# A change to a kernel

A Trainium2 kernel in raw Bass. Each change is traced through the code before it is run; then its result is given, and at the end why.

## The kernel

This version passes the check below. Parts that the changes do not touch are left out, as marked.

~~~python
from contextlib import ExitStack
import numpy as np
import concourse.bass as bass
from concourse import mybir
F32 = mybir.dt.float32
BF16 = mybir.dt.bfloat16
I32 = mybir.dt.int32
U32 = mybir.dt.uint32
ALU = mybir.AluOpType
ACT = mybir.ActivationFunctionType
AX = mybir.AxisListType
P = 128
B = 8
T = 256
D = 128
NT = B * T // P
TILES = 4
# ... lines 18 to 20 left out
HALVES = T // P
# ... lines 22 to 63 left out
        last = v.tensor_scalar(dst[:, j, :], tiles_of(g.x, t, j), g.moments[:, n, 0:1].rearrange("p n o -> p (n o)"),
                               g.rstd[:, n], ALU.subtract, ALU.mult)
# ... lines 66 to 68 left out
        last = v.bn_stats(g.x_stats[:, bass.ds(t * TILES + j, 1), :].rearrange("p n s -> p (n s)"), tiles_of(g.x, t, j))
    return last
def layer0_attention(nc, g, w):
    HEAD, CODES = 8, 2
    SCALE = HEAD ** -0.5
    with ExitStack() as ctx:
        sb = lambda n, s, d=F32: ctx.enter_context(nc.sbuf_tensor("a0_" + n, s, d))
        ps = lambda n, s, d=F32: ctx.enter_context(nc.psum_tensor("a0_" + n, s, d))
# ... lines 77 to 96 left out
        ps_o = ps("ps_o", [P, TILES, D])
# ... lines 98 to 197 left out
        def _(a):
# ... lines 199 to 203 left out
            def turn(t, is_last):
# ... lines 205 to 207 left out
                for c in range(CODES):
                    for s in range(SEQS):
                        i = c * SEQS + s
                        last = a.activation(key_exp[:, c, s * T:(s + 1) * T], ps_k[:, c, s * T:(s + 1) * T], ACT.Exp,
                                            bias=key_max[:, i:i + 1])
# ... lines 213 to 220 left out
def layer0_mlstm(nc, g, w):
    NH, HD = 4, 32
# ... lines 223 to 225 left out
    UNITS = B
    ROWS = UNITS * NH
# ... lines 228 to 230 left out
    with ExitStack() as ctx:
        sb = lambda n, s, d=F32: ctx.enter_context(nc.sbuf_tensor("x0_" + n, s, d))
        ps = lambda n, s, d=F32: ctx.enter_context(nc.psum_tensor("x0_" + n, s, d))
# ... lines 234 to 253 left out
        ps_o = ps("ps_o", [P, 512])
# ... lines 255 to 266 left out
        squared, summed, rms_ready, rms_applied = sem("squared"), sem("summed"), sem("rms_ready"), sem("rms_applied")
# ... lines 268 to 391 left out
        def _(pe):
# ... lines 393 to 423 left out
            def scores(n):
                for pair in range(NH // 2):
                    if n >= 1:
                        pe.wait_ge(weighted, 2 * (n - 1) + pair + 1)
                    for half, part, at, queries in ((0, slice(0, T), 0, T), (1, slice(T, WIDE), P, P)):
                        for h in (2 * pair, 2 * pair + 1):
                            rows = slice(HD * h, HD * (h + 1))
# ... lines 431 to 470 left out
        def _(a):
            a.wait_ge(g.loaded["L0_xattn"], 16)
            for k in range(PIECES):
                rows = slice(k * ROWS, (k + 1) * ROWS)
# ... lines 475 to 495 left out
            for n in range(UNITS):
                a.wait_ge(masked, n + 1)
                for h in range(NH):
                    for half, part in enumerate((slice(0, T), slice(T, WIDE))):
                        last = a.activation(decay[:, n % 2, h, part], decay[:, n % 2, h, part], ACT.Exp,
                                            bias=all_cols[:, n * HALVES + half, 0, h:h + 1])
# ... lines 502 to 505 left out
def layer0_ternary_ffn(nc, g, w):
# ... lines 507 to 509 left out
    with ExitStack() as ctx:
        sb = lambda n, s, d=F32: ctx.enter_context(nc.sbuf_tensor("f0_" + n, s, d))
        ps = lambda n, s, d=F32: ctx.enter_context(nc.psum_tensor("f0_" + n, s, d))
# ... lines 513 to 522 left out
        ps_o = ps("ps_o", [P, TILES, D])
# ... lines 524 to 644 left out
        def _(a):
# ... lines 646 to 655 left out
            for t in range(TURNS):
                if t >= 2:
                    a.wait_ge(out_made, t - 1)
                for c in range(CHUNKS):
                    a.wait_ge(hT_made, t * CHUNKS + c + 1)
                    a.activation(hT[:, t % 2, c, :], ps_h[:, c, :], ACT.Identity, scale=w["ln_w"][:, c:c + 1],
                                 bias=w["ln_b"][:, c:c + 1]).then_inc(hT_ready, 1)
def layer1_state_space(nc, g, w):
    S = 64
    PAD = T + 2
    BIAS_K, BIAS_AT = 96, 32
    with ExitStack() as ctx:
        sb = lambda n, s, d=F32: ctx.enter_context(nc.sbuf_tensor("a1_" + n, s, d))
        ps = lambda n, s, d=F32: ctx.enter_context(nc.psum_tensor("a1_" + n, s, d))
        sem = lambda n: g.semaphore(nc, ctx, "a1_" + n)
# ... lines 671 to 675 left out
        bias_rows, ones_rows, b_rest = sb("bias_rows", [BIAS_K, D], BF16), sb("ones_rows", [BIAS_K, P], BF16), sb("b_rest", [1, 2, D])
# ... lines 677 to 681 left out
        ps_o = ps("ps_o", [P, TILES, D])
# ... lines 683 to 697 left out
        def _(v):
# ... lines 699 to 719 left out
            v.tensor_copy(bias_rows[2 * BIAS_AT:2 * BIAS_AT + 1, :], b_rest[:, 0, :]).then_inc(bias_made, 1)
# ... lines 721 to 735 left out
            def add(t):
                v.wait_ge(out_made, t + 1)
                v.tensor_tensor(tiles_of(g.x, t), tiles_of(g.x, t), ps_o[:, :, :], ALU.add).then_inc(added, 1)
# ... lines 739 to 815 left out
        def _(a):
            a.wait_ge(g.loaded["L1_attn"], 16)
            a.wait_ge(moments_ready, 1)
            a.activation(rstd[:, :], moments[:, :, 1], ACT.Sqrt, bias=g.eps).then_inc(root_ready, 1)
# ... lines 820 to 822 left out
            def shift_tokens(t):
                a.wait_ge(xT_made, t + 1)
                a.activation(xnT[:, :], ps_t[:, :], ACT.Identity, scale=w["norm_w"], bias=w["norm_b"]).then_inc(xnT_ready, 1)
            def copy_projections(t):
                a.wait_ge(xz_made, t + 1)
                a.wait_ge(conv_ready, t)
                a.activation(proj[:, :, 1:T + 1], ps_x[:, :].rearrange("p (s t) -> p s t", s=SEQS), ACT.Identity,
                             bias=w["in_b"][:, 0:1]).then_inc(proj_ready, 1)
                a.activation(zT[:, :], ps_z[:, :], ACT.Identity, bias=w["in_b"][:, 1:2]).then_inc(zT_ready, 1)
            step = Chain(a, act_steps)
            def turn(t, is_last):
# ... lines 834 to 838 left out
                a.activation(soft[:, :], absolute[:, :], ACT.Ln, bias=1.0).then_inc(soft_ready, 1)
# ... lines 840 to 842 left out
                a.activation(decay[:, :], soft[:, :], ACT.Exp, scale=rate[:, 1:2], bias=rate[:, 2:3]).then_inc(decay_ready, 1)
                a.wait_ge(gates_made, t + 1)
                a.activation(gate_b[:, :], ps_b[0:S, :], ACT.Tanh, bias=w["b_b"])
                a.activation(gate_c[:, :], ps_dtc[S:2 * S, :], ACT.Tanh, bias=w["c_b"]).then_inc(tanh_ready, 1)
                a.wait_ge(conv_ready, t + 1)
                a.activation(conv[:, t % 2, :, :], conv[:, t % 2, :, :], ACT.Tanh, bias=w["conv_b"]).then_inc(conv_tanh, 1)
# ... lines 849 to 854 left out
def attention16(nc, g, w, name, tag, scale, from_x, causal, values_from_x=False, tail=None):
    NH, HD = 16, 8
# ... lines 857 to 859 left out
    STACK = STEP * HD
    MAX_ROW = len(PRODUCTS)
    V1 = 32
    WIDE = T + P if causal else 2 * T
    PAIRS = NH // 2
    UNITS = B
# ... lines 866 to 871 left out
    RINGS, HELD, KEPT = 4, 4, 4
    STACK_DMAS = 2 * len(PRODUCTS) + 1
    with ExitStack() as ctx:
        sb = lambda n, s, d=F32: ctx.enter_context(nc.sbuf_tensor(tag + n, s, d))
        ps = lambda n, s, d=F32: ctx.enter_context(nc.psum_tensor(tag + n, s, d))
        sem = lambda n: g.semaphore(nc, ctx, tag + n)
# ... lines 878 to 896 left out
        ps_o, ps_p = ps("ps_o", [P, 512]), ps("ps_p", [P, 512])
# ... lines 898 to 975 left out
        def _(pool):
# ... lines 977 to 983 left out
            def split_in_three(u, which):
                part = lambda k: pieces[:, which, k, :]
# ... lines 986 to 992 left out
                pool.tensor_tensor(part(2), left, part(1), ALU.subtract).then_inc(split, 1)
# ... lines 994 to 1007 left out
        def _(v):
# ... lines 1009 to 1030 left out
            def split_maxima(u):
                rows, left = ps_p[0:NH, 0:T], max_rest[:, u % 2, :]
                part = lambda k: max_pieces[:, u % 2, k, :]
# ... lines 1034 to 1037 left out
                v.tensor_tensor(left, rows, part(0), ALU.subtract).then_inc(maxima_taken, 1)
                v.wait_ge(maxima_taken, u + 1)
                step(v.tensor_copy(part(1), left))
                v.tensor_tensor(part(2), left, part(1), ALU.subtract).then_inc(max_split, 1)
# ... lines 1042 to 1074 left out
            else:
                v.tensor_copy(ident16[:, :], g.ident).then_inc(const_ready, 1)
# ... lines 1077 to 1102 left out
        def _(pe):
# ... lines 1104 to 1110 left out
            def take_sum_bank(kind, of):
                n = sum_uses.index((kind, of))
                if n >= 1:
                    before, which = sum_uses[n - 1]
                    pe.wait_ge(divided if before == "back" else sums_ready, which + 1)
# ... lines 1116 to 1163 left out
            def hide(banks, u, kind):
                if causal:
                    for part in range(2):
                        for i in range(2):
                            rows = slice(STACK * i, STACK * (i + 1))
# ... lines 1169 to 1268 left out
        def _(a):
            a.wait_ge(g.loaded[name], 16)
            def take_tokens(u):
# ... lines 1272 to 1274 left out
                a.activation(xnT[:, :], ps_p[:, 0:T], ACT.Copy).then_inc(tokens_taken, 1)
# ... lines 1276 to 1281 left out
            def take_values(u):
# ... lines 1283 to 1287 left out
                a.activation(v_ones[:, u % KEPT, :, :, 0:HD].rearrange("p j h d -> p (j h) d"),
                             ps_p[:, 0:T].rearrange("p (n d) -> p n d", d=HD), ACT.Copy).then_inc(v_taken, 1)
            def take_probs(r):
# ... lines 1291 to 1293 left out
                a.activation(probs[:, r % HELD, :, :], ps_z[:, :, 0:WIDE], ACT.Exp, scale=scale).then_inc(exped, 1)
            def take_sums(n):
# ... lines 1296 to 1298 left out
                a.activation(sumsT[:, n % 2, :], ps_o[:, 0:T], ACT.Copy).then_inc(sums_ready, 1)
            def take_mixed(u):
                a.wait_ge(mixT_made, u + 1)
                a.activation(mixT[:, u, :], ps_p[:, 0:T], ACT.Copy).then_inc(mix_taken, 1)
# ... lines 1303 to 1336 left out
def layer3_latent_attention(nc, g, w):
    with ExitStack() as ctx:
        sb = lambda n, s, d=F32: ctx.enter_context(nc.sbuf_tensor("a3_" + n, s, d))
        sem = lambda n: g.semaphore(nc, ctx, "a3_" + n)
# ... lines 1341 to 1372 left out
def layer2_attention(nc, g, w):
    SCALE = D ** -0.5
    WIDE = T + P
    with ExitStack() as ctx:
        sb = lambda n, s, d=F32: ctx.enter_context(nc.sbuf_tensor("a2_" + n, s, d))
        ps = lambda n, s, d=F32: ctx.enter_context(nc.psum_tensor("a2_" + n, s, d))
        sem = lambda n: g.semaphore(nc, ctx, "a2_" + n)
# ... lines 1380 to 1382 left out
        minus_max, sums, inverse = sb("minus_max", [P, TILES]), sb("sums", [P, TILES]), sb("inverse", [P, TILES])
# ... lines 1384 to 1470 left out
        def _(a):
            def copy_tokens(t):
                a.wait_ge(xT_made, t + 1)
                a.activation(xnT[:, :], ps_t[:, :], ACT.Copy).then_inc(xnT_ready, 1)
            def turn(t, is_last):
                a.wait_ge(qkv_made, t + 1)
                a.activation(qk[:, :, :], ps_qk[:, :, :], ACT.Copy).then_inc(qk_ready, 1)
# ... lines 1478 to 1480 left out
                for j in range(TILES):
                    n = (j % HALVES + 1) * P
                    last = a.activation(probs[:, j, 0:n], ps_s[:, j, 0:n], ACT.Exp, scale=SCALE,
                                        bias=minus_max[:, j:j + 1], accum_out=sums[:, j:j + 1])
                last.then_inc(exped, 1)
                a.wait_ge(pT_made, t + 1)
                a.activation(probsT[:, :, :], ps_pT[:, :, 0:WIDE], ACT.Copy).then_inc(pT_ready, 1)
# ... lines 1488 to 1495 left out
        last = v.max(top[:, j, :], probs[:, j, 0:E])
# ... lines 1497 to 1500 left out
        last = v.match_replace(rest[:, j, :], top[:, j, :], probs[:, j, :], -2.0)
# ... lines 1502 to 1505 left out
def layer2_experts(nc, g, w):
# ... lines 1507 to 1509 left out
    with ExitStack() as ctx:
        sb = lambda n, s, d=F32: ctx.enter_context(nc.sbuf_tensor("f2_" + n, s, d))
        ps = lambda n, s, d=F32: ctx.enter_context(nc.psum_tensor("f2_" + n, s, d))
        sem = lambda n: g.semaphore(nc, ctx, "f2_" + n)
# ... lines 1514 to 1528 left out
        def _(v):
            v.memset(probs[:, :, E:E + 6], -1.0).then_inc(padded, 1)
            v.wait_ge(padded, 1)
            def turn(t, is_last):
# ... lines 1533 to 1535 left out
                v.tensor_tensor(probs[:, :, 0:E], ps_r[:, :, :], per_token(peak), ALU.subtract).then_inc(shifted, 1)
# ... lines 1537 to 1541 left out
                v.sem_inc(chosen_ready, 1)
# ... lines 1543 to 1615 left out
        def _(a):
            a.wait_ge(g.loaded["L2_ffn"], 16)
            def copy_tokens(t):
                a.wait_ge(xT_made, t + 1)
                a.wait_ge(up_made, t * CHUNKS)
                a.activation(xnT[:, :], ps_t[:, :], ACT.Copy).then_inc(xnT_ready, 1)
            def turn(t, is_last):
                for i in range(CHUNKS):
                    a.wait_ge(up_made, t * CHUNKS + i + 1)
                    a.wait_ge(down_made, t * ITEMS + max(i // CH - 1, 0))
                    a.activation(hT[:, i % 4, :], ps_h[:, i % 2, :], ACT.Gelu, bias=w["b1"][:, i:i + 1]).then_inc(gelu_ready, 1)
# ... lines 1627 to 1629 left out
                    if i == 12:
                        a.wait_ge(chosenT_made, t + 1)
                        a.activation(chosenT[:, :], ps_t[0:E, :], ACT.Copy).then_inc(chosenT_ready, 1)
# ... lines 1633 to 1638 left out
def layer3_block(nc, g, w):
# ... lines 1640 to 1642 left out
    UNITS = B
# ... lines 1644 to 1647 left out
    with ExitStack() as ctx:
        sb = lambda n, s, d=F32: ctx.enter_context(nc.sbuf_tensor("x3_" + n, s, d))
        ps = lambda n, s, d=F32: ctx.enter_context(nc.psum_tensor("x3_" + n, s, d))
        sem = lambda n: g.semaphore(nc, ctx, "x3_" + n)
# ... lines 1652 to 1657 left out
        minus_max, sums, inverse = (sb(n, [P, UNITS * HALVES]) for n in ("minus_max", "sums", "inverse"))
# ... lines 1659 to 1688 left out
        def _(pool):
# ... lines 1690 to 1693 left out
            def invert(n):
                u = ITEMS[n][1]
                pool.wait_ge(var_ready, measured.index(n) + 1)
# ... lines 1697 to 1714 left out
        def _(v):
# ... lines 1716 to 1772 left out
            def layer_norm(n):
                kind, u = ITEMS[n]
                part = tokens[:, tiles(u), :]
                v.wait_ge(rstd_ready, measured.index(n) + 1)
# ... lines 1777 to 1784 left out
                else:
                    step(last)
                    v.tensor_tensor(g.x[:, tiles(u), :], g.x[:, tiles(u), :], part, ALU.add).then_inc(x_added, 1)
# ... lines 1788 to 1818 left out
        def _(pe):
# ... lines 1820 to 1871 left out
            def wait_for_sums_bank(n):
                i = z_uses.index(n)
                if i >= 1:
                    before = z_uses[i - 1]
                    if mlp_at(before) is not None:
                        pe.wait_ge(y_added, mlp_no[before] + 1)
                    else:
                        pe.wait_ge(attended, att_no[before] + 1)
# ... lines 1880 to 1924 left out
        def _(a):
            def take_tokens(n):
# ... lines 1927 to 1929 left out
                a.activation(tokensT[:, n % 2, :], ps_t[:, 0:T], ACT.Copy).then_inc(tT_ready, 1)
            def take_projections(n):
# ... lines 1932 to 1935 left out
                a.activation(qk[:, i % 2, :, :].rearrange("p i t -> p (i t)"), ps_a[:, :], ACT.Copy).then_inc(qk_ready, 1)
                if i >= KEPT:
                    a.wait_ge(z_made, i - KEPT + 1)
                a.activation(values[:, i % KEPT, :, :].rearrange("p j d -> p (j d)"), ps_v[:, 0:T], ACT.Copy).then_inc(v_ready, 1)
            def exponentials(n):
                i, u = att_no[n], ITEMS[n][1]
                a.wait_ge(max_ready, i + 1)
                for half in range(HALVES):
                    j = u * HALVES + half
                    last = a.activation(scores[:, i % 2, half, :], scores[:, i % 2, half, :], ACT.Exp, scale=SCALE,
                                        bias=minus_max[:, j:j + 1], accum_out=sums[:, j:j + 1])
                last.then_inc(exped, 1)
            def take_probs(n):
# ... lines 1949 to 1952 left out
                if ITEMS[n][0] == SELF:
                    a.activation(probsT[:, i % 2, 0:T], ps_p[:, 0:T], ACT.Copy)
                    a.activation(probsT[:, i % 2, T + P:2 * T], ps_p[:, T + P:2 * T], ACT.Copy).then_inc(pT_ready, 1)
                else:
                    a.activation(probsT[:, i % 2, :], ps_p[:, :], ACT.Copy).then_inc(pT_ready, 1)
# ... lines 1958 to 1967 left out
TREES, FAN, DEPTH = 4, 4, 5
NODES = (FAN ** (DEPTH + 1) - 1) // (FAN - 1)
DENSE = 4
ABOVE = [(FAN ** d - 1) // (FAN - 1) for d in range(DEPTH + 1)]
WIDTHS = [TREES * FAN ** (d + 1) for d in range(DENSE)]
ROW = 2 * FAN * D + FAN
def layer1_trees(nc, g, w):
    Q = HALVES * TREES
    UNITS = B
    CHUNKS = [max(n // P, 1) for n in WIDTHS]
    ROWS = [min(n, P) for n in WIDTHS]
    ALL = sum(CHUNKS)
# ... lines 1980 to 1985 stand in the diff
        ps = lambda n, s, d=F32: ctx.enter_context(nc.psum_tensor("f1_" + n, s, d))
        sem = lambda n: g.semaphore(nc, ctx, "f1_" + n)
        xn, xnT = sb("xn", [P, KEPT, HALVES, D]), sb("xnT", [P, T])
        act = [sb("act%d" % d, [P, 2, Q, FAN ** d, FAN]) for d in range(DENSE)]
        here = [sb("here%d" % d, [P, Q, FAN ** d]) for d in range(1, DENSE)]
        low_act = sb("low_act", [P, 2, Q, FAN])
        value, rank_of = sb("value", [P, Q, FAN]), sb("rank_of", [P, Q, FAN])
# ... lines 1993 to 2001 stand in the diff
            sem(n) for n in ("xn_ready", "xT_made", "xnT_ready", "in_made", "act_ready", "masked", "mT_made", "mT_ready",
                             "index_ready", "dots_ready", "low_ready", "scaled", "dense_summed", "summed", "dense_added",
                             "stats_taken", "steps"))
        added = [sem(f"added{low}") for low in range(LOW)]
        gathered = g.gathered
        may_gather, bias_ready = sem("may_gather"), sem("bias_ready")
        block = ctx.enter_context(nc.Block())
        spread = lambda a, n: a.rearrange("p (q o) -> p q o", o=1).broadcast_to([P, Q, n])
        level_at = [2 * 512 + sum(WIDTHS[:d]) for d in range(DENSE - 1)] + [0]
        ps_flat = ps_in[:, :, :].rearrange("p b n -> p (b n)")
        chunks = [(d, ROWS[d], c * P) for d in (3, 2, 1, 0) for c in range(CHUNKS[d])]
        order_at = {}
        for h in STEPS:
            for low, u in ((0, h), (1, h - 1)):
                for j in range(HALVES):
                    if 0 <= u < UNITS:
                        order_at[low, u, j] = len(order_at)
        pointed = {}
        for h in range(-2, UNITS):
            for j in range(HALVES):
                if h >= 0:
                    pointed[1, h, j] = len(pointed)
            if h + 2 < UNITS:
                pointed[0, h + 2, 0] = len(pointed)
# ... lines 2026 to 2053 stand in the diff
            def descend(values, u, q=slice(0, Q), first=False):
                n = q.stop - q.start
                at = node[:, u % 2, q]
                to_children = peak[:, q].rearrange("p (q o) -> p q o", o=1).broadcast_to([P, n, FAN])
                ranks = w["ranks"].rearrange("p (q f) -> p q f", f=FAN)[:, 0:n, :]
                step(v.tensor_reduce(peak[:, q], values, AX.X, ALU.max))
                step(v.tensor_tensor(rank_of[:, q, :], values, to_children, ALU.is_equal))
                step(v.tensor_tensor(rank_of[:, q, :], rank_of[:, q, :], ranks, ALU.mult))
                if first:
                    v.memset(at, float(FAN))
                else:
                    v.tensor_scalar(at, at, float(FAN), float(FAN), ALU.mult, ALU.add)
                step(v.tensor_reduce(peak[:, q], rank_of[:, q, :], AX.X, ALU.max))
                return v.tensor_tensor(at, at, peak[:, q], ALU.subtract)
            def prepare(u):
                for j in range(HALVES):
                    n = u * HALVES + j
                    last = v.tensor_scalar(xn[:, u % KEPT, j, :], g.x[:, n, :], g.moments[:, n, 0:1], g.rstd[:, n:n + 1],
                                           ALU.subtract, ALU.mult)
                last.then_inc(xn_ready, 1)
            def split_bias():
                whole = w["bias"][0:3, 0:sum(WIDTHS)]
                v.memset(ones_rows[:, :], 1.0)
# ... lines 2077 to 2085 stand in the diff
                v.tensor_copy(bias_rows[:, :], bias_left[:, :]).then_inc(bias_ready, 1)
            def point(low, u, q):
                first = w["first_row"][:, low * TILES * TREES + q.start:low * TILES * TREES + q.stop]
                v.tensor_tensor(index[:, u % 2, low, q], node[:, u % 2, q], first, ALU.add).then_inc(index_ready, 1)
            def descend_dense(u):
                v.wait_ge(act_ready, (u + 1) * HALVES)
                of = lambda d: act[d][:, u % 2, :, :, :]
                step(descend(of(0)[:, :, 0, :], u, first=True))
                for d in range(1, DENSE):
                    above = here[d - 2][:, :, :] if d > 1 else None
                    step(v.tensor_tensor(value[:, :, :], rank_of[:, :, :], spread(peak[:, :], FAN), ALU.is_equal))
                    if d == 1:
                        step(v.tensor_copy(here[0][:, :, :], value[:, :, :]))
                    else:
                        n = FAN ** (d - 1)
                        for j in range(HALVES):
                            q = trees_of(j)
                            last = v.tensor_tensor(
                                here[d - 1][:, q, :].rearrange("p q (c f) -> p q c f", f=FAN),
                                above[:, q, :].rearrange("p q (c o) -> p q c o", o=1).broadcast_to([P, TREES, n, FAN]),
                                value[:, q, :].rearrange("p q (o f) -> p q o f", o=1).broadcast_to([P, TREES, n, FAN]), ALU.mult)
                        step(last)
                    m = FAN ** d
                    step(v.tensor_tensor(of(d), of(d),
                                         here[d - 1][:, :, :].rearrange("p q (c o) -> p q c o", o=1).broadcast_to([P, Q, m, FAN]),
                                         ALU.mult))
                    last = v.tensor_reduce(value[:, :, :], of(d).rearrange("p q c f -> p q f c"), AX.X, ALU.add)
                    if d == DENSE - 1:
                        last.then_inc(masked, 1)
                        v.wait_ge(masked, u + 1)
                    else:
                        step(last)
# ... lines 2118 to 2132 stand in the diff
                step(descend(low_act[:, u % 2, q, :], u, q))
                point(1, u, q)
            def add_dense(u):
                v.wait_ge(dense_summed, (u + 1) * HALVES)
                v.tensor_tensor(g.x[:, tiles_in(u), :], g.x[:, tiles_in(u), :], ps_d[:, 0:HALVES, :], ALU.add).then_inc(dense_added, 1)
            def add_low(low, u):
                v.wait_ge(summed, order_at[low, u, HALVES - 1] + 1)
                v.wait_ge(dense_added, u + 1)
                if low > 0:
                    v.wait_ge(added[0], u + 1)
                v.tensor_tensor(g.x[:, tiles_in(u), :], g.x[:, tiles_in(u), :], ps_o[:, low, 0:HALVES, :], ALU.add)\
                    .then_inc(added[low], 1)
            def finish(u):
# ... lines 2146 to 2158 left out
            for h in STEPS:
                here_now, before, ahead = h < UNITS, 0 <= h - 1, h + 3 < UNITS
# ... lines 2161 to 2185 left out
        def _(pe):
# ... lines 2187 to 2194 left out
            def project(u, j):
# ... lines 2196 to 2201 left out
                parts = ((0, 512), (512, 512), (1024, sum(WIDTHS[:3])))
# ... lines 2203 to 2205 left out
                for at, n in parts:
                    last = pe.matmul(ps_flat[:, at:at + n], ones_rows[:, :], bias_rows[:, at:at + n], start=False, stop=True)
                last.then_inc(in_made, 1)
            def turn_masked(u, j):
# ... lines 2210 to 2214 left out
                for i, (d, k, at) in enumerate(chunks):
                    last = pe.transpose(ps_flat[0:k, i * P:(i + 1) * P], flat_act(d, u, j)[:, at:at + k], g.ident)
# ... lines 2217 to 2219 left out
                if u > 0 and j == 0:
                    pe.wait_ge(dense_added, u)
                for i, (d, k, at) in enumerate(chunks):
                    last = pe.matmul(ps_d[:, j, :], maskedT[0:k, i, :], w["out"][0:k, i * P:(i + 1) * P],
                                     start=i == 0, stop=i == ALL - 1)
                last.then_inc(dense_summed, 1)
            def sum_low(low, u, j):
                pe.wait_ge(scaled, order_at[low, u, j] + 1)
                if u > 0 and j == 0:
# ... lines 2229 to 2235 stand in the diff
                transpose_x(u)
                for j in range(HALVES):
                    project(u, j)
            transpose_x(2)
            for j in range(HALVES):
                turn_masked(0, j)
                sum_dense(0, j)
            for j in range(HALVES):
                project(2, j)
            for h in STEPS:
                here_now, before, ahead, next_too = h < UNITS, 0 <= h - 1, h + 3 < UNITS, h + 1 < UNITS
# ... lines 2247 to 2261 left out
                if before:
# ... lines 2263 to 2265 left out
                if before:
                    sum_low(1, h - 1, 1)
        @block.scalar
        def _(a):
            def take_xT(u):
# ... lines 2271 to 2273 left out
                a.activation(xnT[:, :], ps_t[:, 0:T], ACT.Copy).then_inc(xnT_ready, 1)
            def activate(u, j):
                a.wait_ge(in_made, u * HALVES + j + 1)
                for d in range(DENSE):
                    last = a.activation(flat_act(d, u, j), ps_flat[:, level_at[d]:level_at[d] + WIDTHS[d]], ACT.Gelu)
                last.then_inc(act_ready, 1)
            def take_masked(u, j):
                a.wait_ge(mT_made, u * HALVES + j + 1)
                a.wait_ge(dense_summed, u * HALVES + j)
                full = CHUNKS[3] + CHUNKS[2]
                a.activation(maskedT[:, 0:full, :].rearrange("p c n -> p (c n)"), ps_flat[:, 0:full * P], ACT.Copy)
                for i in range(full, ALL):
                    k = chunks[i][1]
                    last = a.activation(maskedT[0:k, i, :], ps_flat[0:k, i * P:(i + 1) * P], ACT.Copy)
                last.then_inc(mT_ready, 1)
            def gelu_low(low, u, j):
                part = low_act[:, u % 2, trees_of(j), :]
                a.wait_ge(dots_ready, order_at[low, u, j] + 1)
                a.activation(part, part, ACT.Gelu).then_inc(low_ready, 1)
            def scale_rows(low, u, j):
# ... lines 2294 to 2300 stand in the diff
                take_xT(u)
                for j in range(HALVES):
                    activate(u, j)
            take_xT(2)
            for j in range(HALVES):
                take_masked(0, j)
            for j in range(HALVES):
                activate(2, j)
            for h in STEPS:
                here_now, before, ahead, next_too = h < UNITS, 0 <= h - 1, h + 3 < UNITS, h + 1 < UNITS
# ... lines 2311 to 2322 left out
                if before:
# ... lines 2324 to 2332 left out
def layer3_rotary(nc, g, w, hid, hid_stats):
    NH, PLAIN, HD, LATENTS = 16, 32, 64, 16
    PAIRS = NH // 2
    WIDE = T + P
    UNITS = B
    ALL = UNITS * PAIRS
    SIDE = 4
    MAX_ROW = LATENTS
# ... lines 2341 to 2343 left out
    RINGS, HELD = 3, 4
    with ExitStack() as ctx:
        sb = lambda n, s, d=F32: ctx.enter_context(nc.sbuf_tensor("r3_" + n, s, d))
        ps = lambda n, s, d=F32: ctx.enter_context(nc.psum_tensor("r3_" + n, s, d))
        sem = lambda n: g.semaphore(nc, ctx, "r3_" + n)
# ... lines 2349 to 2360 left out
        ps_o, ps_b, ps_p = ps("ps_o", [P, 512]), ps("ps_b", [P, 512]), ps("ps_p", [P, 2, 512])
# ... lines 2362 to 2371 left out
        back_made, inverted, mixT_made, y_made, back_taken, summed = (
            sem(n) for n in ("back_made", "inverted", "mixT_made", "y_made", "back_taken", "summed"))
# ... lines 2374 to 2393 left out
        place = lambda kind, of: projection_at[kind, of] % 2
# ... lines 2395 to 2400 left out
        def _(sp):
            for u in range(UNITS):
                sp.wait_ge(rows_copied, u + 1)
                for of_pair in range(2):
                    row = MAX_ROW + HD * of_pair
# ... lines 2406 to 2408 left out
        def _(pool):
# ... lines 2410 to 2418 left out
            for slot in slots:
                u = unit_at(slot)
                if u is not None:
                    for n in range(u * HALVES, (u + 1) * HALVES):
                        pool.tensor_scalar(hid[:, n, :], g.x[:, n, :], g.moments[:, n, 0:1], column(g.rstd, n),
                                           ALU.subtract, ALU.mult).then_inc(hid_started, 1)
# ... lines 2425 to 2430 left out
                if r is not None:
                    pool.wait_ge(taken("queries", r), projection_at["queries", r] // 2 + 1)
                    part, dst = q_swapped[:, r % 2, :], queries[:, r // PAIRS % RINGS, r % PAIRS, :]
                    step(pool.tensor_tensor(part, part, w["sin_q"], ALU.mult))
                    pool.tensor_tensor(dst, dst, part, ALU.add).then_inc(queries_turned, 1)
                u = y_in(slot - BEHIND - 1)
                if u is not None:
                    of = slice(u * HALVES, (u + 1) * HALVES)
                    pool.wait_ge(hid_ready, u + 1)
                    pool.tensor_tensor(g.x[:, of, :], g.x[:, of, :], hid[:, of, :], ALU.add).then_inc(summed, 1)
            pool.wait_ge(summed, UNITS)
        @block.vector
        def _(v):
# ... lines 2444 to 2499 left out
            def add_attention(u):
# ... lines 2501 to 2506 left out
                v.sem_inc(hid_ready, 1)
# ... lines 2508 to 2530 left out
        def _(pe):
            pe.wait_ge(g.loaded["L3_ffn"], 16)
            for j in range(4):
                rows = slice(PLAIN * j, PLAIN * (j + 1))
# ... lines 2535 to 2540 left out
            for c in range(4):
                rows = slice(HD * (c % 2), HD * (c % 2 + 1))
# ... lines 2543 to 2578 left out
            def score(r):
# ... lines 2580 to 2584 left out
                for out, q, n in ((slice(0, P), 0, P), (slice(P, WIDE), P, T)):
                    for i in range(2):
                        rows = slice(HD * i, HD * (i + 1))
                        pe.matmul(ps_s[:, i, out], queries[rows, u % RINGS, p, q:q + P], keys[rows, u % RINGS, 0:n],
                                  start=q == 0, stop=False)
            def shift(r):
# ... lines 2591 to 2595 left out
                for out, k, q in ((slice(0, T), 0, 0), (slice(T, WIDE), P, P)):
                    for i in range(2):
                        rows = slice(HD * i, HD * (i + 1))
                        pe.matmul(ps_z[:, i, out], keys[rows, u % RINGS, k:k + P], queries[rows, u % RINGS, p, q:T],
                                  start=q == 0, stop=False)
            def hide(banks, kind):
                for part in range(2):
                    at, skip, n = PARTS[kind][part]
                    for i in range(2):
                        rows = slice(HD * i, HD * (i + 1))
# ... lines 2606 to 2675 left out
        def _(a):
# ... lines 2677 to 2693 left out
            def take_rows(u):
# ... lines 2695 to 2697 left out
                a.activation(max_rows[:, u % 2, :], ps_b[0:NH, 0:T], ACT.Copy).then_inc(back_taken, 1)
                a.wait_ge(back_taken, back_at["maxima", u] + 1)
                a.sem_inc(rows_copied, 1)
# ... lines 2701 to 2705 left out
            def take_sums(n):
# ... lines 2707 to 2709 left out
                a.activation(sumsT[:, n % 2, :], ps_o[:, 0:T], ACT.Copy).then_inc(sums_ready, 1)
            def take_mixed(u):
# ... lines 2712 to 2714 left out
                a.activation(mixedT[:, :, :, :].rearrange("p j c n -> p (j c n)"), ps_b[:, :], ACT.Copy).then_inc(back_taken, 1)
# ... lines 2716 to 2729 left out
def layer3_routed(nc, g, w, hid, hid_stats):
    E, HIDDEN, CHUNKS = 8, 64, 5
    ALL = E * HIDDEN
    WIDTH = (E + 1) * HIDDEN
    with ExitStack() as ctx:
        sb = lambda n, s, d=F32: ctx.enter_context(nc.sbuf_tensor("e3_" + n, s, d))
        ps = lambda n, s, d=F32: ctx.enter_context(nc.psum_tensor("e3_" + n, s, d))
        sem = lambda n: g.semaphore(nc, ctx, "e3_" + n)
# ... lines 2738 to 2776 left out
        def _(v):
# ... lines 2778 to 2794 left out
            v.tensor_tensor(odds[:, :, 0:E], ps_router, per_token(peak), ALU.subtract).then_inc(odds_shifted, 1)
# ... lines 2796 to 2830 left out
        def _(pe):
# ... lines 2832 to 2856 left out
            def down(n):
# ... lines 2858 to 2861 left out
                for c in range(CHUNKS):
                    rows = min(P, WIDTH - c * P)
                    last = pe.transpose(ps_t[0:rows, c // 4, c % 4 * P:(c % 4 + 1) * P], hidden[:, n % 2, c * P:c * P + rows], g.ident)
                last.then_inc(hT_made, 1)
            def sum_experts(n):
# ... lines 2867 to 2870 left out
                for c in range(CHUNKS):
                    rows = min(P, WIDTH - c * P)
# ... lines 2873 to 2883 left out
        def _(a):
            for t in range(TURNS):
                a.wait_ge(xT_made, t + 1)
                a.activation(featuresT[:, t * TILES:(t + 1) * TILES, :].rearrange("p n d -> p (n d)"), ps_t[:, t % 2, :], ACT.Copy,
                             scale=w["ln2"]).then_inc(xT_ready, 1)
# ... lines 2889 to 2899 left out
            def take_hidden(n):
# ... lines 2901 to 2904 left out
                a.activation(hiddenT[0:HIDDEN, 4, :], ps_t[0:HIDDEN, 1, 0:P], ACT.Copy).then_inc(hT_ready, 1)
# ... lines 2906 to 2924 left out
def layouts(a):
    f = np.float32
    col = lambda x: np.asarray(x).reshape(-1, P).T
    row = lambda x: np.broadcast_to(np.asarray(x).reshape(1, -1), (P, np.asarray(x).size))
# ... lines 2929 to 3027 left out
    for d in (3, 2, 1, 0):
        m = level(w_out, d)
        for c in range(0, len(m), P):
            part = np.zeros((P, D), f)
# ... lines 3032 to 3086 left out
def arrays_of(inputs, names):
# ... lines 3088 to 3092 left out
    ctx = a["ctx_1024"].reshape(NT, P, D)
    arrays["ctx"] = np.ascontiguousarray(ctx)
    arrays["ctxT"] = np.ascontiguousarray(ctx.reshape(NT * P, D).T)
    arrays["tree_table"] = np.ascontiguousarray(np.concatenate([
        a["L1_ffn_W_in"].reshape(TREES * NODES, FAN * D), a["L1_ffn_W_out"].T.reshape(TREES * NODES, FAN * D),
        a["L1_ffn_b_in"].reshape(TREES * NODES, FAN)], axis=1))
# ... lines 3099 to 3107 left out
class Shared:
    def __init__(self):
        self.semaphores = []
    def semaphore(self, nc, ctx, name):
        s = ctx.enter_context(nc.semaphore(name))
        self.semaphores.append(s)
        return s
def build(nc, dram, where, out, names):
    with ExitStack() as ctx:
# ... lines 3117 to 3123 stand in the diff
        width = lambda name: dram["w_" + name].shape[1]
        slots = [ctx.enter_context(nc.sbuf_tensor(f"weights{k}", [P, max(map(width, names[k::2]), default=1)], F32))
                 for k in range(2)]
        shared_sb = ctx.enter_context(nc.sbuf_tensor("shared_sb", [P, width("shared")], F32))
        for name, parts in where.items():
            tiles[name] = shared_sb if name == "shared" else slots[names.index(name) % 2]
            g.loaded[name] = ctx.enter_context(nc.semaphore("loaded_" + name))
            weights[name] = {k: tiles[name][0:r, c:c + n] for k, (r, c, n) in parts.items()}
        g.ident, g.head_blocks, g.seq_starts = (weights["shared"][k] for k in ("ident", "head_blocks", "seq_starts"))
# ... lines 3133 to 3136 left out
        g.tree_table = dram["tree_table"]
        g.mask_qk, g.mask_kq = dram["mask_qk"], dram["mask_kq"]
        g.ctx = ctx.enter_context(nc.sbuf_tensor("ctx_tokens", [P, NT, D], F32))
        g.ctxT = ctx.enter_context(nc.sbuf_tensor("ctx_features", [P, NT * P], F32))
        g.loaded["context"] = ctx.enter_context(nc.semaphore("loaded_context"))
# ... lines 3142 to 3179 left out
~~~

## The check

Each version is built for the chip and then run in the instruction-level simulator with its race detector on. The run must end, and the outputs must be finite and agree with the reference within bounds. A version can fail by a data race, a semaphore race, a deadlock, NaN or inf, wrong values, a read of memory that it has not written, or a refusal by the build. The simulator fills memory that was never written with NaN and refuses most reads of bytes that still belong to an earlier tile.

## Change 1, to the kernel above

~~~diff
--- before.py
+++ after.py
@@ -1980,6 +1980,7 @@
     LOW = DEPTH + 1 - DENSE
     OUT = FAN * D
     KEPT = 5
+    PLACES = 5
     STEPS = range(UNITS + 1)
     with ExitStack() as ctx:
         sb = lambda n, s, d=F32: ctx.enter_context(nc.sbuf_tensor("f1_" + n, s, d))
@@ -1993,9 +1994,11 @@
         peak, node = sb("peak", [P, Q]), sb("node", [P, 2, Q])
         index = sb("index", [P, 2, LOW, Q], U32)
         maskedT = sb("maskedT", [P, ALL, P])
-        bias_rows, ones_rows = sb("bias_rows", [3, sum(WIDTHS)], BF16), sb("ones_rows", [3, P], BF16)
-        bias_left, bias_part, kept = sb("bias_left", [3, sum(WIDTHS)]), sb("bias_part", [3, sum(WIDTHS)]), sb("kept", [3, 3])
-        rows = sb("rows", [P, 2, HALVES, TREES, ROW])
+        ones_rows, kept = sb("ones_rows", [3, P], BF16), sb("kept", [3, 3])
+        rows = sb("rows", [P, PLACES, TREES, ROW])
+        bias_left, bias_part = (rows[0:3, PLACES - 1, :, :].rearrange("p t r -> p (t r)")[:, i * sum(WIDTHS):(i + 1) * sum(WIDTHS)]
+                                for i in range(2))
+        bias_rows = w["bias"][0:3, 0:sum(WIDTHS) // 2].bitcast(BF16)
         ps_t, ps_in, ps_d, ps_o = ps("ps_t", [P, 512]), ps("ps_in", [P, 3, 512]), ps("ps_d", [P, 4, D]), ps("ps_o", [P, LOW, 4, D])
         (xn_ready, xT_made, xnT_ready, in_made, act_ready, masked, mT_made, mT_ready, index_ready, dots_ready,
          low_ready, scaled, dense_summed, summed, dense_added, stats_taken, steps) = (
@@ -2026,28 +2029,32 @@
         trees_of = lambda j: slice(j * TREES, (j + 1) * TREES)
         tiles_in = lambda u: slice(u * HALVES, (u + 1) * HALVES)
         flat_act = lambda d, u, j: act[d][:, u % 2, trees_of(j), :, :].rearrange("p q c f -> p (q c f)")
-        gathered_in = lambda u, j: gathered[u % 2 * HALVES + j]
+        place = lambda u, j: (u * HALVES + j) % PLACES
+        gathered_in = lambda u, j: gathered[place(u, j)]
         @block.gpsimd
         def _(pool):
-            def gather(low, u):
-                for j in range(HALVES):
-                    pool.wait_ge(index_ready, pointed[low, u, j if low else 0] + 1)
+            def gather(low, u, j):
+                pool.wait_ge(index_ready, pointed[low, u, j if low else 0] + 1)
+                pool.sem_inc(may_gather, 1)
+                last_user = divmod(u * HALVES + j - PLACES, HALVES)
+                before = (0, u, j) if low else (1, *last_user)
+                if before in order_at:
+                    pool.wait_ge(summed, order_at[before] + 1)
                     pool.sem_inc(may_gather, 1)
-                    before = (0, u, j) if low else (1, u - 2, j)
-                    if before in order_at:
-                        pool.wait_ge(summed, order_at[before] + 1)
-                        pool.sem_inc(may_gather, 1)
-                    for tree in range(TREES):
-                        pool.indirect_dma_start(
-                            rows[:, u % 2, j, tree, :], None, g.tree_table,
-                            bass.IndirectOffsetOnAxis(index[:, u % 2, low, j * TREES + tree:j * TREES + tree + 1], 0),
-                        ).then_inc(gathered_in(u, j), 16)
-            gather(0, 0)
-            gather(0, 1)
+                for tree in range(TREES):
+                    pool.indirect_dma_start(
+                        rows[:, place(u, j), tree, :], None, g.tree_table,
+                        bass.IndirectOffsetOnAxis(index[:, u % 2, low, j * TREES + tree:j * TREES + tree + 1], 0),
+                    ).then_inc(gathered_in(u, j), 16)
+            gather(0, 0, 0)
+            gather(0, 0, 1)
             for h in range(UNITS):
-                gather(1, h)
-                if 2 <= h + 1 < UNITS:
-                    gather(0, h + 1)
+                if h + 1 < UNITS:
+                    gather(0, h + 1, 0)
+                gather(1, h, 0)
+                if h + 1 < UNITS:
+                    gather(0, h + 1, 1)
+                gather(1, h, 1)
         @block.vector
         def _(v):
             step = Chain(v, steps)
@@ -2077,9 +2084,10 @@
                 v.memset(kept[:, 2:3], 0.0)
                 v.tensor_scalar(kept[:, 0:1], g.ident[0:3, 0:1], -1.0, 1.0, ALU.mult, ALU.add)
                 step(v.tensor_copy(kept[:, 1:2], g.ident[0:3, 2:3]))
-                step(v.tensor_copy(bias_rows[:, :], whole))
+                step(v.tensor_copy(bias_left[:, :], whole))
+                step(v.tensor_copy(bias_rows[:, :], bias_left[:, :]))
                 step(v.tensor_scalar(bias_part[:, :], bias_rows[:, :], kept[:, 2:3], kept[:, 0:1], ALU.subtract, ALU.mult))
-                step(v.tensor_tensor(bias_left[:, :], whole, bias_part[:, :], ALU.subtract))
+                step(v.tensor_tensor(bias_left[:, :], bias_left[:, :], bias_part[:, :], ALU.subtract))
                 step(v.tensor_copy(bias_rows[:, :], bias_left[:, :]))
                 step(v.tensor_scalar(bias_part[:, :], bias_rows[:, :], kept[:, 2:3], kept[:, 1:2], ALU.subtract, ALU.mult))
                 step(v.tensor_tensor(bias_left[:, :], bias_left[:, :], bias_part[:, :], ALU.subtract))
@@ -2118,15 +2126,15 @@
                     step(descend(value[:, :, :], u))
                 point(0, u, slice(0, Q))
             def dots(low, u, j):
-                v.wait_ge(gathered_in(u, j), (u // 2 * LOW + low + 1) * TREES * 16)
+                v.wait_ge(gathered_in(u, j), ((u * HALVES + j) // PLACES * LOW + low + 1) * TREES * 16)
                 sums = low_act[:, u % 2, trees_of(j), :]
                 for k in range(TREES * FAN):
                     tree, f = divmod(k, FAN)
-                    row = rows[:, u % 2, j, tree, f * D:(f + 1) * D]
+                    row = rows[:, place(u, j), tree, f * D:(f + 1) * D]
                     last = v.tensor_tensor_reduce(row, row, xn[:, u % KEPT, j, :], 1.0, 0.0,
                                                   ALU.mult, ALU.add, low_act[:, u % 2, j * TREES + tree, f:f + 1])
                 step(last)
-                v.tensor_tensor(sums, sums, rows[:, u % 2, j, :, 2 * OUT:ROW], ALU.add).then_inc(dots_ready, 1)
+                v.tensor_tensor(sums, sums, rows[:, place(u, j), :, 2 * OUT:ROW], ALU.add).then_inc(dots_ready, 1)
             def go_down(u, j):
                 q = trees_of(j)
                 v.wait_ge(low_ready, order_at[0, u, j] + 1)
@@ -2229,7 +2237,7 @@
                     pe.wait_ge(added[low], u)
                 for k in range(TREES * FAN):
                     tree, f = divmod(k, FAN)
-                    last = pe.matmul(ps_o[:, low, j, :], g.ident, rows[:, u % 2, j, tree, OUT + f * D:OUT + (f + 1) * D],
+                    last = pe.matmul(ps_o[:, low, j, :], g.ident, rows[:, place(u, j), tree, OUT + f * D:OUT + (f + 1) * D],
                                      start=k == 0, stop=k == TREES * FAN - 1)
                 last.then_inc(summed, 1)
             for u in range(2):
@@ -2294,7 +2302,7 @@
                 a.wait_ge(low_ready, order_at[low, u, j] + 1)
                 for k in range(TREES * FAN):
                     tree, f = divmod(k, FAN)
-                    row = rows[:, u % 2, j, tree, OUT + f * D:OUT + (f + 1) * D]
+                    row = rows[:, place(u, j), tree, OUT + f * D:OUT + (f + 1) * D]
                     last = a.activation(row, row, ACT.Copy, scale=low_act[:, u % 2, j * TREES + tree, f:f + 1])
                 last.then_inc(scaled, 1)
             for u in range(2):
@@ -3117,7 +3125,7 @@
         g = Shared()
         g.x = ctx.enter_context(nc.sbuf_tensor("x_tokens", [P, NT, D], F32))
         g.x_loaded = ctx.enter_context(nc.semaphore("x_loaded"))
-        g.gathered = [ctx.enter_context(nc.semaphore(f"gathered{j}")) for j in range(TILES)]
+        g.gathered = [ctx.enter_context(nc.semaphore(f"gathered{j}")) for j in range(TILES + 1)]
         first_stats = ctx.enter_context(nc.semaphore("first_stats"))
         stored = ctx.enter_context(nc.semaphore("stored"))
         tiles, g.loaded, weights = {}, {}, {}
~~~

### Trace

1. Hunks in order.
 - `PLACES = 5` is added.
 - `rows` goes from `[P, 2, HALVES, TREES, ROW]` to `[P, PLACES, TREES, ROW]`. The tensors `bias_left` and `bias_part` become views of place 4, partitions 0:3. `bias_rows` becomes a BF16 bitcast of the first half of `w["bias"]`.
 - `place(u, j)` is added. `gathered_in` is indexed by place. `gather` handles one j and the pool's issue order changes.
 - `split_bias` copies `whole` to `bias_left` first, and later subtracts from `bias_left`.
 - `dots` gets a new wait value and new `rows` indices. `sum_low` and `scale_rows` get new `rows` indices.
 - `g.gathered` grows to `TILES + 1` = 5 semaphores.

2. Shapes. WIDTHS = 16, 64, 256, 1024, so the sum is 1360. ROW = 2·4·128+4 = 1028, and one place holds 4·1028 = 4112 fp32 per partition. The two views take columns 0:1360 and 1360:2720 of 4112, inside the place. Dims t and r of one place are adjacent, so `p t r -> p (t r)` is one run. The bitcast takes 680 fp32 columns, giving 1360 BF16 columns, the width of the old tensor. It starts on an fp32 boundary, so BF16 alignment holds. `ones_rows` and `bias_rows` both start at partition 0 with 3 rows, so the matmul operands still match.

3. Does the bitcast destroy data still needed? `bias_rows` overlays columns 0:680 of `whole`. The new order is `bias_left <- whole`, then `bias_rows <- bias_left`. The old subtraction read `whole` again after `bias_rows` was written; that read is now `bias_left`. All remaining lines of `split_bias` use only `bias_left`, `bias_part`, `bias_rows` and `kept`. The in-place subtraction has identical input and output patterns. Each dependent pair is separated by `step(...)`, and the chain covers the added copy as well. The values are those of the old code: BF16 head, residual kept on rows 1 and 2, second residual on row 2.

4. Can a gather write place 4 while the bias scratch is live? Place 4 is first used by n = u·2+j = 4, that is `gather(0, 2, 0)`. It has `last_user = divmod(-1, 2) = (-1, 1)`, absent from `order_at`, so only `index_ready` guards it: `pointed[0,2,0]` = 4, wait 5. The position of `split_bias` in the Vector body is left out. However, `project(0, ·)` uses `bias_rows`, its `in_made` leads to `act_ready`, and `descend_dense(0)` waits for that before `point(0, 0)`. So the bias work precedes even the first `index_ready`, and far more the fifth. The final `bias_left` read carries `bias_ready`, which the bias matmul needs. Ordered by dependence.

5. Indices of the semaphore waits. `pointed`: (0,0)=0, (0,1)=1, (1,0,0)=2, (1,0,1)=3, (0,2)=4, (1,1,0)=5, (1,1,1)=6, (0,3)=7. `order_at`: (0,0,0)=0, (0,0,1)=1, (0,1,0)=2, (0,1,1)=3, (1,0,0)=4, (1,0,1)=5, (0,2,0)=6, (0,2,1)=7, (1,1,0)=8, (1,1,1)=9. Neither table is altered.

6. Reuse of a place. Low 1 of the same tile waits for `summed` of (0, u, j). Low 0 of tile n waits for (1, tile n−5).
 - n=5 is (2,1): last user divmod(0,2) = (0,0), wait `summed` ≥ 5.
 - n=6 is (3,0): last user (0,1), wait 6.
 - n=9 is (4,1): last user (2,0), matching place 4.
 - n=15 is (7,1): last user (5,0), n=10, place 0.
 A `summed` increment follows the matmuls that read the OUT half, after `scaled` (ACT), `low_ready`, and `dots_ready`, whose instruction reads the last bias columns. The `dots` products and that add therefore precede it. All readers and writers of the place are covered.

7. Is the gathered count right? Place 0 gets n=0, 5, 10, 15, each with two gathers of 4 DMAs of 16. `dots(0, 0, 0)` waits 64, `dots(1, 0, 0)` waits 128, `dots(0, 2, 1)` waits (1·2+0+1)·64 = 192, and `dots(1, 7, 1)` waits (3·2+2)·64 = 512. Place 4: n=4 waits 64 and 128, n=9 192 and 256, n=14 320 and 384. The Trainium skill's DMA page warns that DMAs sharing a semaphore may fill each other's count when both are in flight. Here four DMAs of one gather share it, but the wait takes their complete total, and the next gather on that semaphore is held by `summed`, which comes after the preceding `dots` wait. No wait can be met by the wrong increments.

8. Deadlock by the new pool order? h=0: gather(0,1,0) index ≥ 2; gather(1,0,0) index ≥ 3, summed ≥ 1; gather(0,1,1); gather(1,0,1) index ≥ 4, summed ≥ 2. The waits need only step 0 of the consumers. Step 0 uses tiles of u=0, gathered up front.
 h=1: gather(0,2,0) index ≥ 5, from step 0; gather(1,1,0) index ≥ 6, summed ≥ 3; gather(0,2,1) summed ≥ 5; gather(1,1,1) index ≥ 7, summed ≥ 4. `summed` 5 is (1,0,0), in step 1, whose rows were gathered at h=0. Step 1 consumes low 0 of u=1 and low 1 of u=0, all issued by then.
 Middle, h=4: gather(0,5,0) needs (1,2,1), step 3; gather(0,5,1) needs (1,3,0), step 4, whose gather was at h=3. Last, h=7: only the two low-1 gathers of u=7, needing low 0 of u=7, gathered at h=6. The pool in trip h waits on steps up to h, and step h needs trips up to h−1. No cycle appears, assuming omitted bodies follow the order `order_at` records.

9. Does the moved issue leave `index` unprotected? `point(0, u+2)` rewrites `index[:, u % 2, 0, :]`. `pointed` places it after both `point(1, u, q)`, which follow `go_down(u, j)`; that waits `low_ready` for (0, u, j), after `dots(0, u, j)` waited for the gathers to land. For low 1, `point(1, u, q)` comes in step u, while `dots(1, u-2, j)` belongs to step u−1. A landed gather has finished with its offsets.

10. `may_gather`: its increments fall from 60 to 59 (low 0 has 11 reuse waits instead of 12). No printed line waits on it, and it is incremented by the pool alone.

11. Bias lives longer in the weight slot: PE reads it through `project(7, 1)`. `w["out"]`, in the same slot, is read by `sum_dense` after that tile's projection, so slot protection has to last later anyway. The slot reload lines are left out.

12. Space per partition. Old: 65792 + 2720 + 2·5440 = 79392 bytes. New: 82240 bytes. Growth is 2848 bytes. The total cannot be formed because weight widths are left out. One more semaphore is small; indices 0..4 fit the five-entry list.

13. Weighing. No fault has been found. The riskiest new access is the gather into place 4 over the bias scratch, closed by `pool.wait_ge(index_ready, pointed[low, u, j if low else 0] + 1)` with the dependence through `in_made` and `act_ready`. Next is reuse across five places, closed by `pool.wait_ge(summed, order_at[before] + 1)`. The remaining doubt is the unformed SBUF total and omitted lines. The forecast is a pass.

Verdict before the run: it passes the check (chance of passing: 87 in 100).

### Result

The version failed with a data race.

~~~text
RaceCondition: Single-core race (core 0)
WRITE(f1_low_act) without proper synchronization with prior op READ(f1_low_act) which is Activation instruction #472, but this WRITE is only synchronized with Activation instructions through #453.
Prior Instruction I-8927 : ACT Activation wait:S[f1_low_ready]>=5 out=[dt.float32@f1_rows_set+512:[[20560, 128], [1, 128]]] in=[dt.float32@f1_rows_set+512:[[20560, 128], [1, 128]], 0, dt.float32@f1_low_act_set:[[64, 128], [1, 1]], 0] func=ActivationFunctionType.Copy 
Current Instruction I-6568 : DVE TENSOR_TENSOR_REDUCE wait:S[gathered4]>=64 out=[dt.float32@f1_rows_set+16448:[[20560, 128], [1, 128]], dt.float32@f1_low_act_set:[[64, 128], [1, 1]]] in=[dt.float32@f1_rows_set+16448:[[20560, 128], [1, 128]], dt.float32@f1_xn_set+512:[[1280, 128], [1, 128]], 0, 1] isa_opcode=174 verify=True op_name=TENSOR_TENSOR_REDUCE rd1_en=True subdim=0 shape=CustomDveShape.TTSS imm2=0.0 row=1 perf_max=0 stateful=False 
~~~

## Trying a fix

The prior read is `scale_rows(1, 0, 0)` on ACT: its `f1_low_ready` >= 5 is `order_at[1, 0, 0]` + 1. The current write is `dots(0, 2, 0)`, which waits `gathered4` >= 64. Both use `low_act[:, 0, 0, 0:1]`. Before the change, `gather(0, u)` waited `summed` of (1, u-2, j), which follows `scaled`, so the gathered wait also freed `low_act`. `last_user` now names tile n-5, while `low_act`, indexed by `u % 2`, was last used by tile n-4. For n=4 there is no `summed` wait; later tiles wait for a tile one too early. Low 1 stays covered by (0, u, j). `dots` with low 0 must wait for (1, u-2, j). Waiting there, rather than in `gather`, keeps the five places; `summed` restores the whole order that Vector had.

~~~diff
--- before.py
+++ after.py
@@ -2128,4 +2128,6 @@
             def dots(low, u, j):
                 v.wait_ge(gathered_in(u, j), ((u * HALVES + j) // PLACES * LOW + low + 1) * TREES * 16)
+                if low == 0 and u >= 2:
+                    v.wait_ge(summed, order_at[1, u - 2, j] + 1)
                 sums = low_act[:, u % 2, trees_of(j), :]
                 for k in range(TREES * FAN):
~~~

For `dots(0, 2, 0)` the wait is `summed` >= 5, which comes after `scaled` of (1, 0, 0) and so after the ACT read. The same holds for every u from 2 and both j. A deadlock is unlikely: the older kernel imposed this order through the gather, and the low-1 gathers concerned are issued in trip u-2. No space is added. What remains is a second fault hidden by the first, in left-out lines. Chance of passing: 88 in 100.

The patched version passed the check.

The pass confirms that the added Vector wait removes the race and brings no deadlock; nothing ran on a chip. It cures the fault with more order than `low_act` needs: `scaled` at the same count already follows ACT's read, whereas `summed` also waits for PE's matmuls. The five places and early gathers stay. The printed lines show no other buffer with this fault.

## Why change 1 failed

Engines run in parallel and only semaphores order them, as the Trainium skill's architecture overview states. A wait for a place orders `low_act` only if its count covers that buffer's last reader. Before the change the `gather` wait did. After it the gather for `dots(0, 2, 0)` has no `summed` wait for an older tile, and the one for `dots(0, 2, 1)` waits for 5, where it waited for 6 before. A chip is exposed too: an early write would change a row's scale. Whether timing would expose it was not run.

The trace in hindsight. No step visited `low_act`. Step 6 followed the moved `summed` wait only for `rows` and ended "All readers and writers of the place are covered", which is true of the place. The assumption was that this wait guarded nothing else.

The printed lines showed otherwise: `low_act[:, u % 2, j * TREES + tree, f:f + 1]` is written by `dots` and read by `scale_rows`, still with period two units, while step 4 had found that n=4 has no last user and step 6 that n=5 waits for (0,0) rather than (0,1). Step 9 put this same question to `index`, another `u % 2` buffer, and stopped there.

Step 13 therefore ranked the wrong access as riskiest. The counts in steps 5 to 8 and 10, and the bytes in step 12, hold on recount. The patched version keeps the bias views, the five places and the new gather order, so those conclusions stand beside the fault.

To carry over. When a ring is deepened and its reuse wait moves to an older user, list every other buffer still indexed with the old period whose reuse that wait ordered indirectly. Compare its reuse distance with the new wait's distance, including the first trips that have no wait at all.
